# A change to a kernel

A Trainium2 kernel in raw Bass. Each change is traced through the code before it is run; then its result is given, and at the end why.

## The inputs

From the reference program:

~~~python
kernel_name = 'mk_conv_seq_d2_conv_nchw512_r2_19dfc5'
~~~

The reference program's inputs, by name, type and shape:

~~~text
x: float32 [16, 256, 32, 32]
L0_conv_gn_w: float32 [256]
L0_conv_gn_b: float32 [256]
L0_conv_qkv_w: float32 [768, 256]
L0_conv_qkv_b: float32 [768]
L0_conv_proj_w: float32 [256, 256]
L0_conv_proj_b: float32 [256]
L1_conv_router_w: float32 [8, 256]
L1_conv_router_b: float32 [8]
L1_conv_w1: float32 [8, 64, 256, 1, 1]
L1_conv_w2: float32 [8, 64, 64, 3, 3]
L1_conv_w3: float32 [8, 256, 64, 1, 1]
L1_conv_g1: float32 [64]
L1_conv_b1: float32 [64]
L1_conv_m1: float32 [64]
L1_conv_v1: float32 [64]
L1_conv_g2: float32 [64]
L1_conv_b2: float32 [64]
L1_conv_m2: float32 [64]
L1_conv_v2: float32 [64]
L1_conv_g3: float32 [256]
L1_conv_b3: float32 [256]
L1_conv_m3: float32 [256]
L1_conv_v3: float32 [256]
~~~

## The kernel

This version passes the check below. Parts that the changes do not touch are left out, as marked.

~~~python
from contextlib import ExitStack
import numpy as np
import concourse.bass as bass
from concourse import mybir
F32 = mybir.dt.float32
F32R = mybir.dt.float32r
ALU = mybir.AluOpType
ACT = mybir.ActivationFunctionType
AX = mybir.AxisListType
B, C, H, W = 16, 256, 32, 32
N = H * W
P = 128
CC = C // P
HEADS, D = 4, 64
PAIRS = HEADS // 2
HALF = 512
NH = N // HALF
KT = N // P
QT = HALF // P
BLOCKS = PAIRS * NH
STEPS = BLOCKS * KT
GROUP = 8
SUBSETS = 2 * NH
# ... lines 24 to 26 left out
PW = W + 2
PAD = (H + 2) * PW
TAPS = 6
# ... lines 30 to 55 stand in the diff
        def sb(name, shape, dt=F32):
            return ctx.enter_context(nc.sbuf_tensor(name, shape, dt))
        def pb(name, shape):
            return ctx.enter_context(nc.psum_tensor(name, shape, F32))
        def sem(name):
            return ctx.enter_context(nc.semaphore(name))
# ... lines 62 to 68 left out
        negeye = sb("negeye", [P, P])
# ... lines 70 to 81 left out
        Q1 = sb("Q1", [P, HEADS, N], F32R)
        Q2 = sb("Q2", [P, HEADS, N], F32R)
        K1 = sb("K1", [P, HEADS, N], F32R)
        K2 = sb("K2", [P, HEADS, N], F32R)
        V = sb("V", [P, PAIRS, KT, P])
        v_next = sb("v_next", [P, KT, P])
        prob = sb("prob", [P, PBUF, 2, HALF])
# ... lines 89 to 95 stand in the diff
        hpad = sb("hpad", [P, PAD + 2])
        h2 = sb("h2", [P, HALF])
# ... lines 98 to 105 stand in the diff
        gdev = sb("gdev", [P, CC, SUBSETS])
        gdev2 = sb("gdev2", [P, CC, SUBSETS])
        gvar_in = sb("gvar_in", [P, CC])
# ... lines 109 to 121 left out
        S = pb("S", [P, 2, 2, HALF])
        MS = pb("MS", [P, 2, HALF])
        PV = pb("PV", [P, HALF])
        SB = pb("SB", [P, HALF])
# ... lines 126 to 130 left out
        w_hi_ready = sem("w_hi_ready")
        bn_pow = sem("bn_pow")
        xin_loaded = sem("xin_loaded")
        x2_loaded = sem("x2_loaded")
        v1_loaded = sem("v1_loaded")
        rows_loaded = sem("rows_loaded")
        dup_loaded = [sem(f"dup{n}_loaded") for n in range(PAIRS)]
        y_stored = [sem(f"y{f}_stored") for f in range(4)]
        s_done = sem("s_done")
        exp_done = sem("exp_done")
        pv_done = sem("pv_done")
        add_done = sem("add_done")
        o_saved = sem("o_saved")
        o_norm = sem("o_norm")
# ... lines 145 to 151 stand in the diff
        per_image = {"bias": 1, "row": BLOCKS, "qk": 8, "v": 4, "z": 4, "proj": 4, "gna": 1, "gnb": 1, "router": 1, "conv1": 1, "conv2": 1, "conv3": 4}
        qk_hi = sem("qk_hi")
        qk_lo = sem("qk_lo")
# ... lines 155 to 173 left out
        PAIR_BANKS = [MS[:, :, :], S[:, 0, :, :], S[:, 1, :, :]]
        def in_turn(jobs, all_banks=len(EPILOGUE)):
            turns = []
            for kind, _, f in jobs:
                if kind == "conv2":
                    turns.append((kind, f, turns[-1][2], None))
                else:
                    n = sum(t[0] != "conv2" for t in turns)
                    bank = BANKS[n % (len(BANKS) if n < all_banks else 2)]
                    users = [t for t in turns if t[2] is bank and t[0] != "conv2a"]
# ... lines 184 to 186 left out
        def wait(eng, s, value):
            if not isinstance(value, int) or value > 0:
                eng.wait_ge(s, value)
        def adds_reading(g_image, s):
# ... lines 191 to 213 stand in the diff
            return slice(64 - 64 * a, 128 - 64 * a)
        def px(hf):
            return slice(hf * HALF, hf * HALF + HALF)
        @block.sync
        def _(sp):
            def load_xin(i):
                if not isinstance(i, int) or i > 0:
                    wait(sp, xsplit_ready, 2 * i)
                sp.dma_start(xin[:, :, :], x[i]).then_inc(xin_loaded, 16)
            def load_x2(i):
# ... lines 224 to 230 stand in the diff
                for a in range(2):
                    sp.wait_ge(qk_hi, 2 * (8 * i + f) + a + 1)
                    h = 2 * p + a
                    if kind:
                        src, dst = Q1[own(a), h, px(hf)], Q1[other(a), h, px(hf)]
                    else:
                        src, dst = K1[own(a), h, px(hf)], K2[own(a), h, px(hf)]
                    sp.dma_start(dst.bitcast(F32), src.bitcast(F32)).then_inc(dup_loaded[p], 16)
            def rows(i, b):
                p, hf = b // NH, b % NH
                sp.wait_ge(read["row"], BLOCKS * i + b + 1)
                for a in range(2):
                    r = 64 - 64 * a
                    sp.dma_start(Q2[r:r + 1, 2 * p + a, px(hf)].bitcast(F32),
                                 mrow[QT * a:QT * a + QT, :].bitcast(F32)).then_inc(rows_loaded, 16)
            def shift_h(i):
                sp.wait_ge(read["conv1"], i + 1)
                sp.dma_start(hpad[64:128, 0:PAD], hpad[0:64, 1:PAD + 1]).then_inc(h_saved, 16)
            def store(i, f):
                oc, hf = f // NH, f % NH
                sp.wait_ge(y_ready, 4 * i + f + 1)
# ... lines 252 to 259 stand in the diff
                            rows(i + di, f)
                        if kind == "conv1":
# ... lines 262 to 271 stand in the diff
            sp.dma_start(w_stage, wqkv).then_inc(wqkv_loaded, 16)
            sp.dma_start(negeye[:, :], neg_eye).then_inc(rest_loaded, 16)
            sp.dma_start(wp[:, :, :], wproj).then_inc(rest_loaded, 16)
            sp.dma_start(wr[:, :, :], wrouter).then_inc(rest_loaded, 16)
            sp.dma_start(rbias[:, :], router_b).then_inc(rest_loaded, 16)
            sp.dma_start(ex[:, :, :], experts).then_inc(rest_loaded, 16)
            for f in range(5):
                dup(0, f)
            sp.wait_ge(consts_set, CONSTS_SET)
# ... lines 281 to 285 left out
            for f in range(4):
                sp.wait_ge(y_stored[f], 16 * B)
        @block.gpsimd
        def _(pool):
# ... lines 290 to 297 left out
            count = 1
            fills = [(ones[:, :], 1.0), (hpad[:, :], 0.0), (mix3[:, :, :], 0.0)]
# ... lines 300 to 303 left out
            for dst, value in fills:
                nc.gpsimd.memset(dst, value).then_inc(consts_set, 1)
                count += 1
                pool.wait_ge(consts_set, count)
            def section(i, first, last):
                for s in range(STEPS):
                    b, j = s // KT, s % KT
                    acc = psum_p[:, b % 2, :, :]
                    if j == 1:
                        wait(pool, filled["z"], BLOCKS * i + b - 1)
                    if j > 0:
                        pool.wait_ge(exp_done, STEPS * i + s + 1)
                        if j > 1:
# ... lines 317 to 323 stand in the diff
        def _(pe):
            def split_mm(dst, wl, xl, pairs):
                k = 0
                for c in range(CC):
                    for w, m in pairs:
                        last = nc.tensor.matmul(dst, wl(w, c), xl(m, c), start=(k == 0), stop=(k == 3 * CC - 1))
                        k += 1
                return last
            def job(kind, i, f, before, bank=SB[:, :], at_end=False):
                for k, bi, bf in before:
                    pe.wait_ge(read[k], done(k, bi, bf))
# ... lines 335 to 354 left out
                elif kind == "z":
                    pe.wait_ge(add_done, adds_reading(i, KT * f + KT - 1))
                    for a in range(2):
                        last = nc.tensor.matmul(bank[own(a), :], ones[:, 0:D], psum_p[:, f % 2, a, :], start=True, stop=True)
                elif kind == "proj":
                    hf, oc = f // CC, f % CC
                    if oc == 0:
                        pe.wait_ge(o_norm, BLOCKS * i + BLOCKS - 1 + hf)
                    for c in range(CC):
# ... lines 364 to 371 stand in the diff
                        for c in range(CC):
                            last = nc.tensor.matmul(bank[:, oc:oc + 1], wp[:, c, oc * P:oc * P + P], vec[:, V_QKVB + 4 + c:V_QKVB + 5 + c],
                                                    start=(c == 0), stop=(c == CC - 1))
                elif kind == "router":
# ... lines 376 to 378 left out
                elif kind == "conv1":
# ... lines 380 to 384 left out
                elif kind in ("conv2a", "conv2"):
# ... lines 386 to 390 left out
                    for tap in (range(3) if kind == "conv2a" else range(3, 6)):
                        dy, dx = tap % 3, 2 * (tap // 3)
                        for hf in range(NH):
                            at = (dy + hf * rows_hf) * PW + dx
                            src = hpad[:, at:at + rows_hf * PW].rearrange("p (r w) -> p r w", w=PW)[:, :, 0:W]
                            last = nc.tensor.matmul(bank[own(hf), :], mix[:, M1 + tap * WID:M1 + tap * WID + WID], src,
                                                    start=(tap == 0), stop=(tap == TAPS - 1))
                elif kind == "conv3":
                    oc, hf = f // NH, f % NH
                    if f == 0:
                        pe.wait_ge(read["conv2"], i + 1)
                        if at_end:
                            pe.wait_ge(mix_rest_ready, 2)
                    last = nc.tensor.matmul(bank, mix3[:, hf, oc * P:oc * P + P], h2[:, :], start=True, stop=True)
# ... lines 405 to 426 stand in the diff
                wait(pe, exp_done, STEPS * i + s - 1)
                for a in range(2):
                    h = 2 * p + a
                    nc.tensor.matmul(S[:, s % 2, a, :], K1[:, h, kt * P:kt * P + P], Q1[:, h, px(hf)], start=True, stop=False)
                    if kt == 0 and a == 0:
                        pe.wait_ge(rows_loaded, 32 * (BLOCKS * i + b + 1))
                    last = nc.tensor.matmul(S[:, s % 2, a, :], K2[:, h, kt * P:kt * P + P], Q2[:, h, px(hf)], start=False, stop=True)
                last.then_inc(s_done, 1)
            def pv(i, s):
                b, kt = s // KT, s % KT
                if s == 0:
                    pe.wait_ge(read["v"], 4 * i + 4)
                if s == KT * NH:
                    pe.wait_ge(v1_loaded, 16 * i + 16)
                if kt == 0:
                    wait(pe, o_saved, BLOCKS * i + b)
                pe.wait_ge(exp_done, STEPS * i + s + 1)
                for a in range(2):
                    last = nc.tensor.matmul(PV[own(a), :], V[:, b // NH, kt, a * D:a * D + D], prob[:, s % PBUF, a, :],
                                            start=(kt == 0), stop=(kt == KT - 1))
                last.then_inc(pv_done, 1)
            pe.wait_ge(norm_loaded, 32)
            turns = in_turn(PROLOGUE, len(BANKS))
            for kind, f, bank, last_user in turns[:BEFORE_PAIRS]:
                job(kind, 0, f, [(last_user[0], 0, last_user[1])] if last_user else [], bank)
# ... lines 452 to 494 stand in the diff
        @block.scalar
        def _(act):
            def exps(i, s):
                before = s - PBUF if s >= PBUF else max(r for r in range(STEPS) if r % PBUF == s % PBUF) - STEPS
                wait(act, pv_done, STEPS * i + before + 1)
                if before >= 0:
                    act.wait_ge(add_done, adds_reading(i, before))
                elif not isinstance(i, int) or i > 0:
                    act.wait_ge(add_done, adds_reading(i - 1, STEPS + before))
                act.wait_ge(s_done, STEPS * i + s + 1)
# ... lines 505 to 512 stand in the diff
                    act.wait_ge(filled["qk"], 8 * i + f + 1)
                    wait(act, qk_lo, 8 * i + f - 1)
                    dst = Q1 if isq else K1
                    col = V_QKVB + (0 if isq else 2) + p
                    nc.scalar.activation(qk_raw[:, f % 2, :], bank, ACT.Identity, bias=vec[:, col:col + 1]).then_inc(read["qk"], 1)
                    act.wait_ge(read["qk"], 8 * i + f + 1)
                    wait(act, s_done, STEPS * (i - 1) + KT * NH * (p + 1))
                    for a in range(2):
                        nc.scalar.activation(dst[own(a), 2 * p + a, px(hf)], qk_raw[own(a), f % 2, :], ACT.Copy).then_inc(qk_hi, 1)
                elif kind == "v":
                    act.wait_ge(filled["v"], 4 * i + f + 1)
                    wait(act, pv_done, STEPS * (i - 1) + KT * NH)
                    wait(act, v1_loaded, 16 * i)
                    src = bank.rearrange("p (t q n) -> p t q n", t=2, q=PAIRS)
                    nc.scalar.activation(V[:, 0, 2 * f:2 * f + 2, :], src[:, :, 0, :], ACT.Copy)
                    nc.scalar.activation(v_next[:, 2 * f:2 * f + 2, :], src[:, :, 1, :], ACT.Copy).then_inc(read["v"], 1)
                elif kind == "z":
                    act.wait_ge(filled["z"], 4 * i + f + 1)
                    wait(act, o_norm, 4 * i + f - 1)
                    nc.scalar.activation(rz[:, f % 2, :], bank, ACT.Copy).then_inc(read["z"], 1)
                elif kind == "router":
                    act.wait_ge(read["router"], i + 1)
                    nc.scalar.activation(rexp[:, :], logit[:, :], ACT.Exp, scale=-1.0).then_inc(rexp_ready, 1)
                elif kind == "conv1":
                    act.wait_ge(filled["conv1"], i + 1)
                    rows_hf = H // NH
                    for hf in range(NH):
                        at = (1 + hf * rows_hf) * PW + 1
                        dst = hpad[0:64, at:at + rows_hf * PW].rearrange("p (r w) -> p r w", w=PW)[:, :, 0:W]
                        src = bank[own(hf), :].rearrange("p (r w) -> p r w", w=W)
                        last = nc.scalar.activation(dst, src, ACT.Relu, bias=bn_c[own(hf), 0:1], scale=bn_s[own(hf), 0:1])
                    last.then_inc(read["conv1"], 1)
                elif kind == "conv2":
                    act.wait_ge(filled["conv2"], i + 1)
                    nc.scalar.activation(h2[:, :], bank, ACT.Relu, bias=bn_c[:, 1:2], scale=bn_s[:, 1:2]).then_inc(read["conv2"], 1)
                elif kind == "conv3":
                    oc = f // NH
                    act.wait_ge(read["conv3"], 4 * i + f + 1)
                    nc.scalar.activation(y[:, f % YBUF, :], y[:, f % YBUF, :], ACT.Relu, bias=bn_c[:, 2 + oc:3 + oc]).then_inc(y_ready, 1)
            def normalise(i, c):
                if c == 0:
                    act.wait_ge(aff, 3 * i + 3)
                    wait(act, filled["qk"], 8 * i)
                nc.scalar.activation(x_hi[:, c, :], xin[:, c, :], ACT.Identity, bias=gbi[:, c:c + 1], scale=gsc[:, c:c + 1])
                nc.scalar.activation(xin[:, c, :], xin[:, c, :], ACT.Identity, bias=gbi[:, c:c + 1],
                                     scale=gsc[:, c:c + 1]).then_inc(xn_ready, 1)
            act.wait_ge(wqkv_loaded, 16)
            nc.scalar.activation(w_hi[:, :, :], w_stage, ACT.Copy).then_inc(w_hi_ready, 1)
            for c in range(CC):
                normalise(0, c)
            for kind, f, bank, _ in in_turn(PROLOGUE, len(BANKS)):
                job(kind, 0, f, bank)
# ... lines 565 to 587 stand in the diff
        def _(dve):
            def stats(i, c):
                dve.wait_ge(xin_loaded, 16 * i + 16)
                for hf in range(NH):
                    last = nc.vector.bn_stats(bst[:, c, 2 * hf:2 * hf + 2, :].rearrange("p s k -> p (s k)"), xin[:, c, px(hf)])
                last.then_inc(stats_ready, 1)
            def affine(i):
                dve.wait_ge(rs_ready, i + 1)
                nc.vector.tensor_tensor(gsc[:, :], grs[:, :], vec[:, V_GNW:V_GNW + CC], ALU.mult).then_inc(aff, 1)
                dve.wait_ge(aff, 3 * i + 1)
                nc.vector.tensor_tensor(gms[:, :], gsum[:, :, 1], gsc[:, :], ALU.mult).then_inc(aff, 1)
                dve.wait_ge(aff, 3 * i + 2)
                nc.vector.tensor_tensor(gbi[:, :], vec[:, V_GNB:V_GNB + CC], gms[:, :], ALU.subtract).then_inc(aff, 1)
            def split_x(i, c):
                dve.wait_ge(xn_ready, 2 * i + c + 1)
                wait(dve, filled["qk"], 8 * i)
# ... lines 604 to 616 stand in the diff
            def job(kind, i, f, bank=SB[:, :]):
                if kind in ("gna", "gnb", "proj", "router", "conv3", "row", "bias"):
                    dve.wait_ge(filled[kind], done(kind, i, f))
                if kind == "gna":
                    nc.vector.reduce_sum(gsum[:, :, :], bank[:, 0:CC * SUBSETS * 3].rearrange("p (c s k) -> p c k s", c=CC, k=3),
                                         AX.X).then_inc(read["gna"], 1)
                    dve.wait_ge(read["gna"], i + 1)
# ... lines 624 to 631 left out
                elif kind == "bias":
                    nc.vector.tensor_tensor(pbias[:, :], bank[:, 0:CC], vec[:, V_PROJB:V_PROJB + CC], ALU.add).then_inc(read["bias"], 1)
                elif kind == "gnb":
                    nc.vector.reduce_sum(gvar_of[:, :], bank[:, 0:CC * SUBSETS].rearrange("p (c s) -> p c s", c=CC),
                                         AX.X).then_inc(read["gnb"], 1)
                    dve.wait_ge(read["gnb"], i + 1)
                    dve.wait_ge(gvar_part, i + 1)
                    nc.vector.tensor_tensor(gvar[:, :], gvar_of[:, :], gvar_in[:, :], ALU.add).then_inc(gvar_ready, 1)
                elif kind == "qk":
                    p, isq, hf = f // 4, f % 4 // 2, f % 2
                    hi = Q1 if isq else K1
                    for a in range(2):
                        h = 2 * p + a
                        dve.wait_ge(qk_hi, 2 * (8 * i + f) + a + 1)
                        dst = Q2[own(a), h, px(hf)] if isq else K1[other(a), h, px(hf)]
                        last = nc.vector.tensor_tensor(dst, qk_raw[own(a), f % 2, :], hi[own(a), h, px(hf)].bitcast(F32), ALU.subtract)
                    last.then_inc(qk_lo, 1)
                elif kind == "proj":
                    hf, oc = f // CC, f % CC
                    dve.wait_ge(x2_loaded, 16 * i + 16)
                    nc.vector.scalar_tensor_tensor(out=x2[:, oc, px(hf)], in0=bank, scalar=pbias[:, oc:oc + 1],
                                                   in1=x2[:, oc, px(hf)], op0=ALU.add, op1=ALU.add,
                                                   accum_out=pool4[:, oc, hf:hf + 1]).then_inc(read["proj"], 1)
                    if f == 3:
                        dve.wait_ge(read["proj"], 4 * i + 4)
# ... lines 657 to 661 left out
                elif kind == "router":
                    nc.vector.scalar_tensor_tensor(out=logit[:, :], in0=bank[:, 0:E], scalar=1.0 / N, in1=rbias[:, :],
                                                   op0=ALU.mult, op1=ALU.add).then_inc(read["router"], 1)
                elif kind == "conv3":
                    oc, hf = f // NH, f % NH
                    if f >= YBUF:
                        wait(dve, y_stored[f - YBUF], 16 * i + 16)
                    else:
                        wait(dve, y_stored[f + YBUF if f + YBUF < 4 else f], 16 * i)
                    nc.vector.scalar_tensor_tensor(out=y[:, f % YBUF, :], in0=bank, scalar=bn_s[:, 2 + oc:3 + oc],
                                                   in1=x2[:, oc, px(hf)], op0=ALU.mult, op1=ALU.add).then_inc(read["conv3"], 1)
            def reciprocal(i, f, part):
                cols = slice(part * HALF // 2, (part + 1) * HALF // 2)
# ... lines 675 to 685 stand in the diff
                nc.vector.tensor_scalar(rden[:, :], rexp[:, :], 1.0, None, ALU.add).then_inc(rw_chain, 1)
                dve.wait_ge(rw_chain, 2 * i + 1)
                nc.vector.reciprocal(rw[:, :], rden[:, :]).then_inc(rw_chain, 1)
                dve.wait_ge(rw_chain, 2 * i + 2)
            def mix_experts(i, e0, e1):
                for e in range(e0, e1):
                    if e == 0:
                        gates(i)
                        wait(dve, filled["conv3"], 4 * i)
                        nc.vector.tensor_scalar(mix[:, :], ex[:, 0, :], rw[:, 0:1], None, ALU.mult).then_inc(mix_chain, 1)
                    else:
                        dve.wait_ge(mix_chain, E * i + e)
                        nc.vector.scalar_tensor_tensor(out=mix[:, :], in0=ex[:, e, :], scalar=rw[:, e:e + 1], in1=mix[:, :],
                                                       op0=ALU.mult, op1=ALU.add).then_inc(mix_chain, 1)
                    if e == E - 1:
                        dve.wait_ge(mix_chain, E * i + E)
                        for hf in range(NH):
                            last = nc.vector.tensor_copy(mix3[own(hf), hf, :], mix[own(hf), M1 + M2:MIX])
                        last.then_inc(mix_ready, 1)
            def mix_last(i):
                gates(i)
                n = E * i
                for c0, c1 in ((0, M1), (M1, M1 + M2), (M1 + M2, MIX)):
                    for e in range(E):
                        if e == 0:
                            if c0 == 0:
                                dve.wait_ge(filled["conv3"], 4 * i)
# ... lines 713 to 733 left out
            for kind, f, bank, _ in turns[:BEFORE_PAIRS]:
                job(kind, 0, f, bank)
                if kind == "gnb":
# ... lines 737 to 739 left out
                    split_x(0, 0)
                    split_x(0, 1)
            dve.wait_ge(bn_pow, 1)
            nc.vector.tensor_tensor(bn_s[:, :], bn_rs[:, :], vec[:, V_G:V_G + 4], ALU.mult).then_inc(dve_set, 1)
            dve.wait_ge(dve_set, 3)
            nc.vector.tensor_tensor(bn_ms[:, :], bn_s[:, :], vec[:, V_M:V_M + 4], ALU.mult).then_inc(dve_set, 1)
# ... lines 746 to 757 stand in the diff
                if n == 8:
                    job("row", 0, 0)
            dve.wait_ge(consts_set, CONSTS_SET)
# ... lines 761 to 801 stand in the diff
_ORDER = ["x", "vecs", "router_b", "wqkv", "wproj", "wrouter", "experts", "neg_eye", "group_avg"]
def _chunks(v):
# ... lines 804 to 844 left out
~~~

## The check

Each version is built for the chip and then run in the instruction-level simulator with its race detector on. The run must end, and the outputs must be finite and agree with the reference within bounds. A version can fail by a data race, a semaphore race, a deadlock, NaN or inf, wrong values, a read of memory that it has not written, or a refusal by the build. The simulator fills memory that was never written with NaN and refuses most reads of bytes that still belong to an earlier tile. The race detector takes semaphore waits and drains, with what follows from them, as order. Queue order serves between TensorE's matmuls and transposes, except in the row-tile case below; on another engine it does not order a compute instruction's write after an earlier compute instruction's read, whatever the distance. It also counts as data races, when nothing orders them, two engines on one PSUM bank and 32-partition quadrant, reads included; two matmuls from different row tiles of one tiling mode into one bank and quadrant; and two Pool instructions in which different Q7 cores both read or both write the same 16 partitions, the cores being counted from each operand's start partition. A wait on an engine's compute instruction covers its earlier compute instructions. Most reads of SBUF or PSUM bytes last written under another tensor's name are refused, padding included.

## Change 1, to the kernel above

~~~diff
--- before.py
+++ after.py
@@ -30,26 +30,30 @@
 M1, M2, M3 = CC * WID, TAPS * WID, C
 MIX = M1 + M2 + M3
 YBUF = 3
-PBUF = 3
+PBUF = 4
 V_GNW, V_GNB, V_QKVB, V_PROJB, V_G, V_B, V_M, V_V = 0, 2, 4, 10, 12, 16, 20, 24
 VECS = 28
-SIDE = {
-    0: [("z", -1, 3)], 1: [("qk", 0, 5), ("proj", -1, 0)], 2: [("qk", 0, 6), ("qk", 0, 7)], 3: [("proj", -1, 1)],
-    4: [None, ("row", 0, 1)], 5: [("proj", -1, 2)], 7: [("proj", -1, 3), ("gna", 1, 0)],
-    8: [("router", -1, 0), ("gnb", 1, 0)], 12: [None, ("row", 0, 2)], 15: [None, ("z", 0, 0)], 16: [("qk", 1, 0)],
-    17: [("qk", 1, 1)], 18: [("qk", 1, 2)], 19: [("qk", 1, 3)], 20: [("conv1", -1, 0)], 21: [("row", 0, 3)],
-    22: [("v", 1, 0), ("v", 1, 1)], 23: [("conv2a", -1, 0)], 24: [("conv2", -1, 0), ("z", 0, 1)],
-    25: [None, ("conv3", -1, 0)], 26: [None, ("z", 0, 2)], 27: [None, ("conv3", -1, 1)], 28: [None, ("v", 1, 2)],
-    29: [("conv3", -1, 2), ("row", 1, 0)], 30: [("v", 1, 3), ("conv3", -1, 3)], 31: [("qk", 1, 4)],
-}
-NORMALISE = {0: (-1, 3), 21: (0, 0), 26: (0, 1), 29: (0, 2)}
+TURNS = STEPS // 2
+MID = {0: [("qk", 0, 5)], 1: [("qk", 0, 7)], 2: [("row", 0, 1)], 3: [("proj", -1, 2)], 4: [("gnb", 1, 0)],
+       5: [("router", -1, 0)], 6: [("row", 0, 2)], 8: [("qk", 1, 0)], 9: [("qk", 1, 2)], 10: [("row", 0, 3)],
+       11: [("v", 1, 1)], 12: [("v", 1, 2)], 13: [("conv3", -1, 0)], 14: [("row", 1, 0), ("conv3", -1, 2)],
+       15: [("qk", 1, 4)]}
+LATE = {0: [("qk", 0, 6)], 1: [("proj", -1, 0)], 2: [("proj", -1, 1)], 3: [("gna", 1, 0)], 4: [("proj", -1, 3)],
+        8: [("qk", 1, 1)], 9: [("qk", 1, 3)], 10: [("v", 1, 0)], 13: [("conv3", -1, 1)], 14: [("conv3", -1, 3)],
+        15: [("v", 1, 3)]}
+HALVES = {0: [("z", -1, 3)], 4: [("z", 0, 0)], 8: [("z", 0, 1)], 11: [("conv1", -1, 0)],
+          12: [("conv2a", -1, 0), ("conv2", -1, 0)], 13: [("z", 0, 2)]}
 PROLOGUE = [("gna", 0, 0), ("gnb", 0, 0)] + [("qk", 0, f) for f in range(4)] + [("v", 0, f) for f in range(4)] + [("qk", 0, 4), ("bias", 0, 0)]
 EPILOGUE = ([("z", 0, 3)] + [("proj", 0, f) for f in range(4)] + [("router", 0, 0), ("conv1", 0, 0),
             ("conv2a", 0, 0), ("conv2", 0, 0)] + [("conv3", 0, f) for f in range(4)])
-FILLS_AHEAD = 6
-FILLS = [3, 3, 2, 2, 0, 3, 3, 2, 3, 1, 2, 3, 1, 1, 1, 1, 2, 2, 3, 2, 2, 0, 3, 2, 3, 3, 1, 3, 1, 2, 3, 1]
-STATS_STEPS, AFFINE_STEP, NORM_STEPS, SPLIT_STEPS = (3, 6), 9, (11, 14), (13, 14)
-MIX_STEPS = {8: 1, 10: 1, 12: 2, 14: 1, 16: 1, 17: 1, 18: 1}
+AHEAD = 4
+FIRST_PAIRS = 8 + AHEAD
+RECIPROCAL_1 = {1: (-1, 3), 5: (0, 0), 10: (0, 1), 14: (0, 2)}
+RECIPROCAL_2 = {2: (-1, 3), 6: (0, 0), 11: (0, 1), 15: (0, 2)}
+NORMALISE = {2: (-1, 3), 6: (0, 0), 11: (0, 1), 15: (0, 2)}
+STATS_0, STATS_1, AFFINE, NORM, SPLIT, RSTD_STEP = 2, 3, 5, 6, 7, 10
+MIX_MID = {6: 1, 11: 1}
+MIX_LATE = {6: 1, 7: 1, 8: 1, 9: 1, 10: 2}
 def build(nc, x, vecs, router_b, wqkv, wproj, wrouter, experts, neg_eye, group_avg, out):
     ctx = ExitStack()
     with ctx:
@@ -89,7 +93,6 @@
         w_stage = prob[:, :, :, :].rearrange("p b a n -> p (b a n)")[:, 0:CC * 3 * C].rearrange("p (c n) -> p c n", c=CC)
         psum_p = sb("psum_p", [P, 2, 2, HALF])
         qk_raw = sb("qk_raw", [P, 2, HALF])
-        o_raw = sb("o_raw", [P, 2, HALF])
         rz = sb("rz", [P, 2, HALF])
         o = sb("o", [P, CC, N])
         x2 = sb("x2", [P, CC, N])
@@ -98,8 +101,7 @@
         y = sb("y", [P, YBUF, HALF])
         mix = sb("mix", [P, MIX])
         mix3 = sb("mix3", [P, NH, C])
-        mx = sb("mx", [P, 2, 2 * QT, NH])
-        mx1 = sb("mx1", [P, 2 * QT])
+        mx = sb("mx", [P, 2, 2 * QT])
         mrow = sb("mrow", [2 * QT, P], F32R)
         bst = sb("bst", [P, CC, SUBSETS, 3])
         gsum = sb("gsum", [P, CC, 3])
@@ -145,7 +147,6 @@
         rz_ready = sem("rz_ready")
         max_filled = sem("max_filled")
         max_read = sem("max_read")
-        max_ready = sem("max_ready")
         h_saved = sem("h_saved")
         filled = {k: sem(k + "_filled") for k in ("qk", "v", "z", "proj", "gna", "gnb", "router", "conv1", "conv2", "conv3", "row", "bias")}
         read = {k: sem(k + "_read") for k in ("qk", "v", "z", "proj", "gna", "gnb", "router", "conv1", "conv2", "conv3", "row", "bias")}
@@ -191,23 +192,21 @@
             return g_image * (STEPS - BLOCKS) + (s // KT) * (KT - 1) + max(1, s % KT)
         def done(kind, i, f):
             return per_image[kind] * i + f + 1
-        def jobs_of(s, first, last):
-            gone = {-1} if first else set()
-            gone |= {1} if last else set()
-            return [j for j in SIDE.get(s, []) if j and j[1] not in gone]
+        def jobs_of(place, t, first, last):
+            return [j for j in place.get(t, []) if not (first and j[1] < 0) and not (last and j[1] > 0)]
+        def all_jobs(t, first, last):
+            return jobs_of(MID, t, first, last) + jobs_of(LATE, t, first, last) + jobs_of(HALVES, t, first, last)
+        def in_range(di, first, last):
+            return not (first and di < 0) and not (last and di > 0)
         def sections(eng, section):
             section(0, True, False)
             section(1, False, False)
             with eng.Fori(2, B - 1) as i:
                 section(i, False, False)
             section(B - 1, False, True)
-        def is_second(s, job):
-            return SIDE[s].index(job) == 1
-        def fills_at(i, s, last):
-            first_fill = 16 + FILLS_AHEAD + sum(FILLS[:s])
-            fills = [divmod(n, 16) for n in range(first_fill, first_fill + FILLS[s])]
-            return [(i + b // BLOCKS, b % BLOCKS, m) for b, m in fills if not (last and b >= BLOCKS)]
-        FIRST_PAIRS = (16 + FILLS_AHEAD) // 2
+        def fill_at(i, n, last):
+            b, m = divmod(n + 8 + AHEAD, 8)
+            return None if last and b >= BLOCKS else (i + b // BLOCKS, b % BLOCKS, m)
         def own(a):
             return slice(64 * a, 64 * a + 64)
         def other(a):
@@ -224,7 +223,8 @@
                 wait(sp, read["conv3"], 4 * i)
                 sp.dma_start(x2[:, :, :], x[i]).then_inc(x2_loaded, 16)
             def load_v1(i):
-                sp.wait_ge(pv_done, STEPS * i + 1)
+                wait(sp, pv_done, STEPS * i)
+                sp.wait_ge(read["v"], 4 * i + 4)
                 sp.dma_start(V[:, 1, :, :], v_next[:, :, :]).then_inc(v1_loaded, 16)
             def dup(i, f):
                 p, kind, hf = f // 4, f % 4 // 2, f % 2
@@ -252,8 +252,10 @@
                 sp.dma_start(out[i, :, oc, px(hf)], y[:, f % YBUF, :]).then_inc(y_stored[f], 16)
             def section(i, first, last):
                 load_v1(i)
-                for s in range(STEPS):
-                    for kind, di, f in jobs_of(s, first, last):
+                if not last:
+                    load_xin(i + 1)
+                for t in range(TURNS):
+                    for kind, di, f in all_jobs(t, first, last):
                         if kind == "qk":
                             dup(i + di, f)
                         if kind == "row":
@@ -262,10 +264,7 @@
                             shift_h(i + di)
                         if kind == "conv3":
                             store(i + di, f)
-                    if s == STEPS - 1:
-                        load_x2(i)
-                    if s == 0 and not last:
-                        load_xin(i + 1)
+                load_x2(i)
             load_xin(0)
             sp.dma_start(vec[:, :], vecs).then_inc(norm_loaded, 16)
             sp.dma_start(gavg[:, :], group_avg).then_inc(norm_loaded, 16)
@@ -317,7 +316,7 @@
                             pool.wait_ge(add_done, adds_reading(i, s) - 1)
                         first_in = prob[:, (s - 1) % PBUF, :, :] if j == 1 else acc
                         nc.gpsimd.tensor_tensor(acc, first_in, prob[:, s % PBUF, :, :], ALU.add).then_inc(add_done, 1)
-                    if s == AFFINE_STEP - 1 and not last:
+                    if s == RSTD_STEP and not last:
                         rstd(i + 1)
             sections(pool, section)
         @block.tensor
@@ -364,8 +363,8 @@
                         last = nc.tensor.matmul(bank, wp[:, c, oc * P:oc * P + P], o[:, c, px(hf)],
                                                 start=(c == 0), stop=(c == CC - 1))
                 elif kind == "row":
-                    pe.wait_ge(max_ready, BLOCKS * i + f + 1)
-                    last = nc.tensor.matmul(bank[0:2 * QT, 0:P], mx1[:, :], negeye[:, :], start=True, stop=True)
+                    pe.wait_ge(max_read, 8 * (BLOCKS * i + f + 1))
+                    last = nc.tensor.matmul(bank[0:2 * QT, 0:P], mx[:, f % 2, :], negeye[:, :], start=True, stop=True)
                 elif kind == "bias":
                     pe.wait_ge(rest_loaded, 16 * 5)
                     for oc in range(CC):
@@ -405,22 +404,24 @@
                 if kind != "conv2a":
                     last.then_inc(filled[kind], 1)
             def max_fill(i, b, m):
-                p, hf, a, t, nh = b // NH, b % NH, m // (2 * QT), m // 2 % QT, m % 2
-                h = 2 * p + a
+                p, hf = b // NH, b % NH
+                h = 2 * p + m // QT
                 if m == 0:
-                    pe.wait_ge(qk_lo, 8 * i + 4 * p + 4)
-                    pe.wait_ge(dup_loaded[p], 32 * 4 * (i + 1))
-                wait(pe, max_read, 64 * i + 16 * b + m - 1)
-                q0 = hf * HALF + t * P
-                nc.tensor.matmul(MS[:, m % 2, :], Q1[:, h, q0:q0 + P], K1[:, h, px(nh)],
-                                 start=True, stop=True).then_inc(max_filled, 1)
-            def max_fill_pair(n, b, m):
+                    pe.wait_ge(qk_lo, 8 * i + 4 * p + 3 + hf)
+                    pe.wait_ge(dup_loaded[p], 32 * (4 * i + 3 + hf))
+                pe.wait_ge(max_read, 32 * i + 8 * b + m)
+                q0 = hf * HALF + m % QT * P
+                for nh in range(NH):
+                    last = nc.tensor.matmul(MS[:, nh, :], Q1[:, h, q0:q0 + P], K1[:, h, px(nh)], start=True, stop=True)
+                last.then_inc(max_filled, 1)
+            def max_fill_pair(n):
                 if n >= 3:
-                    pe.wait_ge(max_read, 2 * (n - 2))
-                h, q0 = m // (2 * QT), b * HALF + m // 2 % QT * P
+                    pe.wait_ge(max_read, n - 2)
+                h, q0 = n % 8 // QT, n // 8 * HALF + n % QT * P
                 for nh in range(NH):
-                    nc.tensor.matmul(PAIR_BANKS[n % 3][:, nh, :], Q1[:, h, q0:q0 + P], K1[:, h, px(nh)],
-                                     start=True, stop=True).then_inc(max_filled, 1)
+                    last = nc.tensor.matmul(PAIR_BANKS[n % 3][:, nh, :], Q1[:, h, q0:q0 + P], K1[:, h, px(nh)],
+                                            start=True, stop=True)
+                last.then_inc(max_filled, 1)
             def scores(i, s):
                 b, kt = s // KT, s % KT
                 p, hf = b // NH, b % NH
@@ -452,43 +453,38 @@
             pe.wait_ge(qk_lo, 4)
             pe.wait_ge(dup_loaded[0], 32 * 4)
             for n in range(FIRST_PAIRS):
-                max_fill_pair(n, n // 8, 2 * n % 16)
+                max_fill_pair(n)
                 if n in JOB_AFTER_PAIR:
                     kind, f, bank, last_user = turns[BEFORE_PAIRS + JOB_AFTER_PAIR.index(n)]
                     job(kind, 0, f, [(last_user[0], 0, last_user[1])], bank)
                 if n == 9:
                     pe.wait_ge(read["qk"], 5)
                     job("row", 0, 0, [])
-            pe.wait_ge(max_read, 2 * FIRST_PAIRS)
+            pe.wait_ge(max_read, FIRST_PAIRS)
             pe.wait_ge(consts_set, CONSTS_SET)
             scores(0, 0)
-            last_job = SIDE[max(SIDE)][-1]
+            scores(0, 1)
             def section(i, first, last):
-                held = [("row", 0, 0)] if first else [(last_job[0], i - 1 + last_job[1], last_job[2])]
-                for s in range(STEPS):
-                    fills = fills_at(i, s, last)
-                    jobs = jobs_of(s, first, last)
-                    if s < STEPS - 1:
-                        scores(i, s + 1)
-                    elif not last:
-                        scores(i + 1, 0)
-                    for at in fills[0:1]:
-                        max_fill(*at)
-                    for second in (False, True):
-                        for j in jobs:
-                            if is_second(s, j) == second:
-                                kind, di, f = j
-                                job(kind, i + di, f, [] if kind == "conv2" else held)
-                                held = [(kind, i + di, f)]
-                        if not second:
-                            for at in fills[1:2]:
-                                max_fill(*at)
-                            pv(i, s)
-                            for at in fills[2:]:
-                                max_fill(*at)
+                held = [("row", 0, 0)] if first else [("v", i, 3)]
+                for t in range(TURNS):
+                    for half, place in ((0, MID), (1, LATE)):
+                        if t < TURNS - 1:
+                            scores(i, 2 * t + 2 + half)
+                        elif not last:
+                            scores(i + 1, half)
+                        at = fill_at(i, 2 * t + half, last)
+                        if at:
+                            max_fill(*at)
+                        for kind, di, f in jobs_of(place, t, first, last):
+                            job(kind, i + di, f, held)
+                            held = [(kind, i + di, f)]
+                    pv(i, 2 * t)
+                    pv(i, 2 * t + 1)
+                    for kind, di, f in jobs_of(HALVES, t, first, last):
+                        job(kind, i + di, f, [] if kind == "conv2" else held)
+                        held = [(kind, i + di, f)]
             sections(pe, section)
-            kind, di, f = [j for s in sorted(SIDE) for j in jobs_of(s, False, True)][-1]
-            pe.wait_ge(read[kind], done(kind, B - 1 + di, f))
+            pe.wait_ge(read["z"], BLOCKS * B - 1)
             pe.wait_ge(o_saved, BLOCKS * B)
             for kind, f, bank, last_user in in_turn(EPILOGUE):
                 job(kind, B - 1, f, [(last_user[0], B - 1, last_user[1])] if last_user else [], bank, at_end=True)
@@ -505,8 +501,8 @@
                 nc.scalar.activation(prob[:, s % PBUF, :, :], S[:, s % 2, :, :], ACT.Exp, scale=D ** -0.5).then_inc(exp_done, 1)
             def save_o(i, b):
                 act.wait_ge(pv_done, STEPS * i + KT * b + KT)
-                wait(act, o_norm, BLOCKS * i + b - 1)
-                nc.scalar.activation(o_raw[:, b % 2, :], PV[:, :], ACT.Copy).then_inc(o_saved, 1)
+                wait(act, filled["proj"], 4 * (i - 1) + 2 + 2 * (b % NH))
+                nc.scalar.activation(o[:, b // NH, px(b % NH)], PV[:, :], ACT.Copy).then_inc(o_saved, 1)
             def job(kind, i, f, bank=SB[:, :]):
                 if kind == "qk":
                     p, isq, hf = f // 4, f % 4 // 2, f % 2
@@ -565,23 +561,23 @@
             act.wait_ge(dve_set, DVE_SET)
             act.wait_ge(consts_set, CONSTS_SET)
             exps(0, 0)
+            exps(0, 1)
             def section(i, first, last):
-                for s in range(STEPS):
-                    if s % KT == 0:
-                        if s:
-                            save_o(i, s // KT - 1)
-                        elif not first:
-                            save_o(i - 1, BLOCKS - 1)
-                    if s < STEPS - 1:
-                        exps(i, s + 1)
-                    elif not last:
-                        exps(i + 1, 0)
-                    for kind, di, f in jobs_of(s, first, last):
+                for t in range(TURNS):
+                    for half, place in ((0, MID), (1, LATE)):
+                        if t < TURNS - 1:
+                            exps(i, 2 * t + 2 + half)
+                        elif not last:
+                            exps(i + 1, half)
+                        for kind, di, f in jobs_of(place, t, first, last):
+                            job(kind, i + di, f)
+                        if t == NORM and not last:
+                            normalise(i + 1, half)
+                    if t % 4 == 3:
+                        save_o(i, t // 4)
+                    for kind, di, f in jobs_of(HALVES, t, first, last):
                         job(kind, i + di, f)
-                    if s in NORM_STEPS and not last:
-                        normalise(i + 1, NORM_STEPS.index(s))
             sections(act, section)
-            save_o(B - 1, BLOCKS - 1)
             for kind, f, bank, _ in in_turn(EPILOGUE):
                 job(kind, B - 1, f, bank)
         @block.vector
@@ -604,13 +600,11 @@
                 nc.vector.tensor_tensor(x_lo[:, c, :], xin[:, c, :], x_hi[:, c, :].bitcast(F32),
                                         ALU.subtract).then_inc(xsplit_ready, 1)
             def max_reduce(i, b, m):
-                n = 64 * i + 16 * b + m + 1
+                n = 32 * i + 8 * b + m + 1
+                if m == 0:
+                    wait(dve, filled["row"], BLOCKS * i + b - 1)
                 dve.wait_ge(max_filled, n)
-                nc.vector.reduce_max(mx[:, b % 2, m // 2, m % 2:m % 2 + 1], MS[:, m % 2, :], AX.X).then_inc(max_read, 1)
-                if m == 15:
-                    dve.wait_ge(max_read, n)
-                    wait(dve, filled["row"], BLOCKS * i + b)
-                    nc.vector.tensor_tensor(mx1[:, :], mx[:, b % 2, :, 0], mx[:, b % 2, :, 1], ALU.max).then_inc(max_ready, 1)
+                nc.vector.reduce_max(mx[:, b % 2, m:m + 1], MS[:, :, :], AX.XY).then_inc(max_read, 1)
             def row(i, b):
                 wait(dve, rows_loaded, 32 * (BLOCKS * i + b))
                 nc.vector.tensor_copy(mrow[:, :], SB[0:2 * QT, 0:P]).then_inc(read["row"], 1)
@@ -675,11 +669,9 @@
                 dve.wait_ge(read["z"], 4 * i + f + 1)
                 nc.vector.reciprocal(rz[:, f % 2, cols], rz[:, f % 2, cols]).then_inc(rz_ready, 1)
             def normalise_o(i, f):
-                reciprocal(i, f, 1)
                 dve.wait_ge(rz_ready, 2 * (4 * i + f) + 2)
                 dve.wait_ge(o_saved, BLOCKS * i + f + 1)
-                wait(dve, filled["proj"], 4 * i)
-                nc.vector.tensor_tensor(o[:, f // NH, px(f % NH)], o_raw[:, f % 2, :], rz[:, f % 2, :],
+                nc.vector.tensor_tensor(o[:, f // NH, px(f % NH)], o[:, f // NH, px(f % NH)], rz[:, f % 2, :],
                                         ALU.mult).then_inc(o_norm, 1)
             def gates(i):
                 dve.wait_ge(rexp_ready, i + 1)
@@ -746,12 +738,8 @@
             dve.wait_ge(dve_set, 4)
             nc.vector.tensor_tensor(bn_c[:, :], vec[:, V_B:V_B + 4], bn_ms[:, :], ALU.subtract).then_inc(dve_set, 1)
             for n in range(FIRST_PAIRS):
-                b, m = n // 8, 2 * n % 16
-                dve.wait_ge(max_filled, 2 * n + 2)
-                nc.vector.reduce_max(mx[:, b, m // 2, :], PAIR_BANKS[n % 3], AX.X).then_inc(max_read, 2)
-                if n == 7:
-                    dve.wait_ge(max_read, 16)
-                    nc.vector.tensor_tensor(mx1[:, :], mx[:, 0, :, 0], mx[:, 0, :, 1], ALU.max).then_inc(max_ready, 1)
+                dve.wait_ge(max_filled, n + 1)
+                nc.vector.reduce_max(mx[:, n // 8, n % 8:n % 8 + 1], PAIR_BANKS[n % 3], AX.XY).then_inc(max_read, 1)
                 if n - 1 in JOB_AFTER_PAIR:
                     kind, f, bank, _ = turns[BEFORE_PAIRS + JOB_AFTER_PAIR.index(n - 1)]
                     job(kind, 0, f, bank)
@@ -761,41 +749,39 @@
             dve.wait_ge(rest_loaded, 16 * 5)
             def section(i, first, last):
                 mixed = 0
-                for s in range(STEPS):
-                    fills = fills_at(i, s, last)
-                    jobs = jobs_of(s, first, last)
-                    slow = [j for j in jobs if j[0] == "qk" or is_second(s, j)]
-                    for at in fills[0:1]:
-                        max_reduce(*at)
-                    for kind, di, f in jobs:
-                        if (kind, di, f) not in slow:
+                for t in range(TURNS):
+                    for half, place in ((0, MID), (1, LATE)):
+                        at = fill_at(i, 2 * t + half, last)
+                        if at:
+                            max_reduce(*at)
+                        for kind, di, f in jobs_of(place, t, first, last):
                             job(kind, i + di, f)
-                    for at in fills[1:2]:
-                        max_reduce(*at)
-                    for kind, di, f in slow:
-                        job(kind, i + di, f)
-                    for at in fills[2:]:
-                        max_reduce(*at)
-                    if s in NORMALISE and not (first and NORMALISE[s][0] < 0):
-                        di, f = NORMALISE[s]
-                        reciprocal(i + di, f, 0)
-                    if s - 1 in NORMALISE and not (first and NORMALISE[s - 1][0] < 0):
-                        di, f = NORMALISE[s - 1]
-                        normalise_o(i + di, f)
-                    if s in STATS_STEPS and not last:
-                        stats(i + 1, STATS_STEPS.index(s))
-                    if s == AFFINE_STEP and not last:
-                        affine(i + 1)
-                    if s in SPLIT_STEPS and not last:
-                        split_x(i + 1, SPLIT_STEPS.index(s))
-                    if s in MIX_STEPS and not first:
-                        mix_experts(i - 1, mixed, mixed + MIX_STEPS[s])
-                        mixed += MIX_STEPS[s]
+                        if half == 0:
+                            if t in RECIPROCAL_1 and in_range(RECIPROCAL_1[t][0], first, last):
+                                reciprocal(i + RECIPROCAL_1[t][0], RECIPROCAL_1[t][1], 0)
+                            if t in RECIPROCAL_2 and in_range(RECIPROCAL_2[t][0], first, last):
+                                reciprocal(i + RECIPROCAL_2[t][0], RECIPROCAL_2[t][1], 1)
+                        elif t in NORMALISE and in_range(NORMALISE[t][0], first, last):
+                            normalise_o(i + NORMALISE[t][0], NORMALISE[t][1])
+                        if not last:
+                            if half == 1 and t == STATS_0:
+                                stats(i + 1, 0)
+                            if half == 0 and t == STATS_1:
+                                stats(i + 1, 1)
+                            if half == 1 and t == AFFINE:
+                                affine(i + 1)
+                            if t == SPLIT:
+                                split_x(i + 1, half)
+                        count = (MIX_LATE if half else MIX_MID).get(t, 0)
+                        if count and not first:
+                            mix_experts(i - 1, mixed, mixed + count)
+                            mixed += count
             sections(dve, section)
             for kind, f, bank, _ in in_turn(EPILOGUE):
                 job(kind, B - 1, f, bank)
                 if kind == "z":
                     reciprocal(B - 1, f, 0)
+                    reciprocal(B - 1, f, 1)
                     normalise_o(B - 1, f)
                 if kind == "router":
                     mix_last(B - 1)
~~~

### Trace

1. Hunks in order.
- Constants: `PBUF` 3→4; `SIDE`/`FILLS` are replaced by `MID`, `LATE`, `HALVES` over 16 turns; `FIRST_PAIRS` 11→12.
- SBUF: `o_raw` and `mx1` go, `mx` becomes [P,2,8], `prob` grows by one slot. Semaphore `max_ready` goes.
- Helpers: `jobs_of`, `fill_at`, `in_range`.
- SP: `load_v1` has new waits, `load_xin` moves first, `load_x2` moves after the loop.
- Pool: `rstd` after step 10.
- PE: `row` reads `mx` on `max_read`; `max_fill` fills both MS banks with new `qk_lo` and `dup_loaded` thresholds; scores run two steps ahead; a new section loop; the epilogue waits on `read["z"]`.
- ACT: `save_o` writes `o` directly; `exps(0, 1)` is added.
- DVE: `AX.XY` reduce, in-place `normalise_o`, new schedule.

2. Space and slots. `prob` gains 2*512*4 = 4096 bytes per partition and `o_raw` gives back 4096, while `mx`/`mx1` shrink. `exps(i, s)` waits for pv and add of s-4: for s=2 `before` is 30-32 = -2, and slot 2 was last used by step 30 of the previous image, which is consistent. `w_stage` needs 1536 floats of 4096. Space and prob reuse are in order.

3. Can PE, ACT and Pool block each other? At turn t PE issues scores 2t+2 and 2t+3, which need exps 2t and 2t+1 from the turn before. ACT's exps 2t+2 needs pv 2t-2, also from the turn before. Pool stops after add 10 for `rstd`, which needs `gnb` at turn 4; exps 15 needs add 11 and runs in turn 6. `stats` runs at turns 2 late and 3 mid, before `gna` at LATE 3; `affine` at 5 late precedes `normalise` at 6. No cycle shows.

4. Rows and mx. With 12 prologue pairs, n=0..7 fill block 0 and n=8..11 fill block 1, m=0..3. In a section, half-step n gives divmod(n+12, 8): n=0 is block 1 m=4, n=4 is block 2 m=0, n=12 is block 3, n=20 is the next image's block 0. `row` 1 at MID 2 needs `max_read` 16, met by fills of turns 0 and 1; row 2 at MID 6 needs fills 4..11; row 3 at MID 10 needs 12..19; row (1,0) at MID 14 needs 20..27. Slot reuse is closed by `wait(dve, filled["row"], BLOCKS * i + b - 1)`. In the prologue PE's row after pair 9 needs 8 reductions, and DVE does the ninth before its row job, so it goes through.

5. MS without alternating banks. `pe.wait_ge(max_read, 32 * i + 8 * b + m)` holds each fill until the previous reduce has finished both banks, and the reduce waits for `max_filled` on the second matmul. No bank conflict.

6. Is `o` safe now that ACT writes it raw? `save_o` for block b waits `filled["proj"]` for 4(i-1)+2+2*(b%2): proj 0,1 read hf 0 and proj 2,3 read hf 1, so old readers are gone, and those proj matmuls waited for `o_norm`. `normalise_o` waits `o_saved` and reads and writes the same element in place. PV reuse waits `o_saved`. Sound.

7. `load_v1` waits `pv_done` STEPS*i, so old reads of `V[:, 1]` are over, and `read["v"]` 4i+4, so `v_next` is written. PV for pair 1 waits `v1_loaded`. Good. `load_xin(i + 1)` still waits for `xsplit_ready`.

8. Does the epilogue wait cover SB? In the last section the last SB job is `conv3(-1, 3)` at LATE 14, after `z(0, 2)` at HALVES 13, so `read["z"]` alone does not cover it. However, ACT's conv3 job waits `read["conv3"]` 4(i-1)+4 in turn 14, before `save_o(i, 3)` in turn 15, and PE waits `o_saved` BLOCKS*B. DVE's SB read is therefore ordered; `BANKS` being left out does not matter here.

9. The new dup threshold. Before, `max_fill` waited `32 * 4 * (i + 1)`: all four f of a pair, eight DMAs, nothing else of that pair outstanding. Now it is `pe.wait_ge(dup_loaded[p], 32 * (4 * i + 3 + hf))`. For image 0, block 2 (p=1, hf=0) the value is 96, meant as f=4,5,6 done. f=7 also increments `dup_loaded[1]`, by 2 DMAs of 16. Is f=7's dup held until after this wait?
- PE issues `qk(0, 7)` at MID 1, and the wait stands at n=4, turn 2 half 0, so the producer of f=7 precedes the wait in PE order.
- SP's `dup(0, 7)` waits only `qk_hi` 2*7+a+1, that is 15 and 16. It waits for no `dup_loaded`.
- ACT's qk job for f=7 waits `filled["qk"]` 8, `qk_lo` 6, `read["qk"]` 8, and an `s_done` that is trivial for image 0. None depends on f=6's DMA.
- DVE's `qk_lo` depends on `qk_hi` only.

So f=6's and f=7's DMAs can be in flight together on one semaphore. The Trainium skill's DMA page states that completion is not FIFO per issuing engine, and that a wait with two DMAs in flight on one semaphore can pass before the earlier one has landed. The 96 can therefore be made of 64 from f=4,5 plus a mixture from f=6 and f=7, and PE may read `Q1[other]` of hf 0 before it lands.

10. Do the other waits of this fill rescue it? `qk_lo` 8i+7 shows that DVE subtracted f=6, which says nothing of the DMA copy. `max_read` is unrelated. The same pattern returns at n=20 for image i+1, pair 0: f=2 and f=3 are issued at MID 9 and LATE 9, the wait is in turn 10 with value 32*(4(i+1)+3). For hf=1 the full count is waited, so that one is sound.

11. Other shared DMA counters for contrast: `rows_loaded` is serialised by DVE's wait before each `mrow` copy; `y_stored` has one semaphore per f; `v1_loaded` has one DMA per image. The partial dup wait is the only one found.

12. Remaining places. `held` is `("v", i, 3)`, which matches LATE 15 of the previous section. conv2 follows conv2a at once. Mix counts sum to 2+6 = 8, ending at turn 11 mid before conv1 at HALVES 11. Writes to Q1/K1 for pair 1 at turn 15 wait `s_done` for all 32 scores, issued at turn 14.

13. Weighing. Nothing printed suggests a deadlock, a space refusal or a bank conflict. The partial wait on `dup_loaded[p]` can be met by different increments on any schedule, first in image 0 at turn 2. A data race on `Q1` follows from the same fault, but the semaphore wait itself is met first. The forecast is a semaphore race.

Verdict before the run: it fails with a semaphore race (chance of passing: 14 in 100).

### Result

The version failed with a semaphore race.

~~~text
SemaphoreRace: SP (I-98) increments semaphore 112:dup1_loaded from 96 to 112 and is not ordered after PE (I-1156)'s wait for it >= 96, which can be met by SP (I-78) (incremented it to 16), SP (I-80) (incremented it to 32), SP (I-90) (incremented it to 48), SP (I-92) (incremented it to 64), SP (I-94) (incremented it to 80), SP (I-96) (incremented it to 96) and also by SP (I-80) (incremented it to 32), SP (I-90) (incremented it to 48), SP (I-92) (incremented it to 64), SP (I-94) (incremented it to 80), SP (I-96) (incremented it to 96) and this update: on hardware the wait may pass after either.
~~~

## Trying a fix

Step 9 found this: PE's wait for `dup1_loaded` >= 96 in `max_fill` is the image 0, block 2 case, and SP (I-98) is the first DMA of `dup(0, 7)`. The wait must count all four copies, 32 * 4 per image, for either `hf`.

~~~diff
--- before.py
+++ after.py
@@ -409,5 +409,5 @@
                 if m == 0:
                     pe.wait_ge(qk_lo, 8 * i + 4 * p + 3 + hf)
-                    pe.wait_ge(dup_loaded[p], 32 * (4 * i + 3 + hf))
+                    pe.wait_ge(dup_loaded[p], 32 * 4 * (i + 1))
                 pe.wait_ge(max_read, 32 * i + 8 * b + m)
                 q0 = hf * HALF + m % QT * P
~~~

Counting 128 per image leaves no uncounted DMA in flight: the next image's copies need later PE jobs. No deadlock should follow, since PE issues f=7 at MID 1 before the fill in turn 2, and f=3 at LATE 9 before the fill in turn 10; neither copy depends on those fills. The hf=1 value is unchanged. `qk_lo` may keep its partial count because DVE raises it in order. The main risk is a hidden fault elsewhere in the new schedule. Chance of passing: 82 in 100.

The patched version passed the check.

The patched version passed, but was not run on a chip. The run confirms that the full count cures the fault for both `hf == 0` uses of the line, blocks 2 and 0. It adds more order than needed: for `hf == 0` the fill again waits for the copies of f=7 or f=3, which it does not read, so the earlier start on the copies is given up. The partial `qk_lo` threshold and the rest of the change stay.

## Why change 1 failed

The deciding rule, for a wait that counts DMA increments, is that an increment which the wait did not count is safe only when ordered after that wait or after the increments it counted. The Trainium skill's DMA page adds that completion is not FIFO per issuing engine. Before the change, `32 * 4 * (i + 1)` left no copy of the pair uncounted. On that page's rule, a chip could let `max_fill` read a half of `Q1` that has not landed (not run).

The trace in hindsight. The forecast was right, for the right cause; steps 9 and 10 decided it. The result settles step 9's question of whether f=7 is held back: it is not.

Step 9's mixture "from f=6 and f=7" is one possible case; the message's example leaves out the first copy of f=4, issued by `dup(0, 4)` before the sections. Step 10's second place, n=20 with f=2 and f=3, is not named by the message, and the patched version mends it through the same line. The data race on `Q1` in step 13 was not reported by a run.

The mix counts of step 12 do sum to 8, but that this is all of them rests on `E`, which is left out. Step 3 rests in part on the unprinted body of `rstd`.

To carry over. When a change lowers a wait on a shared DMA semaphore from the full count to a partial one, check each later DMA on that semaphore that the wait does not count. Its increment must be ordered after the wait or after the increments that the wait counts. If it is ordered after neither, the count does not say which transfers have landed.
